# Gated cross-attention followed by a gated top-4 mixture-of-experts feed-forward layer

A Trainium2 kernel in raw Bass, and a series of changes to it. Each change is traced through the code, then its result is given.

Each engine runs its own program, and counting semaphores are what order the engines against one another. `steps` walks the 64 batches as a software pipeline, from step -1 to step 65: the tensor engine forms logits, transposes and products in PSUM, the vector engine masks, reduces and normalises, the scalar engine takes exponentials and copies PSUM to SBUF, and gpsimd multiplies the exponentials by the `fside` factors. Most per-batch buffers have two slots chosen by the parity of the batch, and the waits name absolute counts such as `t + 1`. Then 16 groups of four batches pass through 16 blocks of experts each, with fp16 high and low parts feeding the matmuls. The sync engine loads inputs ahead of use and stores each finished group.

## The inputs

The reference program's inputs, by name, type and shape:

~~~text
x: float32 [64, 128, 128]
ctx_1024: float32 [64, 77, 128]
fside_BxSxS2_0: float32 [64, 128, 77]
mask_BxSxS2_ik1: int32 [64, 128, 77]
g_xattn: float32 [1]
g_ffn: float32 [1]
L0_xattn_wq_k: float32 [128, 128]
L0_xattn_wq_b: float32 [128]
L0_xattn_wk_k: float32 [128, 128]
L0_xattn_wk_b: float32 [128]
L0_xattn_wv_k: float32 [128, 128]
L0_xattn_wv_b: float32 [128]
L0_xattn_wo_k: float32 [128, 128]
L0_xattn_wo_b: float32 [128]
L0_ffn_expert_sel: float32 [32, 128]
L0_ffn_keys: float32 [32, 128, 64]
L0_ffn_values: float32 [32, 64, 128]
~~~

## The kernel

This version passes the check below. Parts that the changes do not touch are left out, as marked.

~~~python
from contextlib import ExitStack
import numpy as np
import concourse.bass as bass
from concourse import mybir
F32 = mybir.dt.float32
F16 = mybir.dt.float16
BF16 = mybir.dt.bfloat16
I32 = mybir.dt.int32
ALU = mybir.AluOpType
ACT = mybir.ActivationFunctionType
AX = mybir.AxisListType
ABSMAX = bass.bass_isa.ReduceOp.absmax
P = 128
B, S, D = 64, 128, 128
KEYS = 77
H, DH = 16, 8
QUADS = 4
KMAIN = 64
KREM = KEYS - KMAIN
HALF = H // 2
EXPERTS, FE, TOP = 32, 64, 4
BLOCKS = EXPERTS * FE // P
TILES = 4
GROUPS = B // TILES
GT = TILES * P
UNROLL = 4
LAG = 4
X_CUTS = [0, 8, 36, 64]
MAIN_STEP = P + 2 * DH
REM_STEP = P + HALF * DH
EPS = 1e-5
HIDDEN_SHIFT = 2.0 ** -5
SCALED_EXP = 12
LEAST_EXP = 20
EXP_MASK = 0x7F800000
CHUNKS = [("rem", 0), ("main", 0), ("main", 1), ("main", 2),
          ("main", 3), ("rem", 1), ("main", 4), ("main", 5),
          ("main", 6), ("main", 7)]
SETS = [CHUNKS[0:4], CHUNKS[4:8], CHUNKS[8:10]]
def build(nc, x, ctx_in, fside, mask, g_xattn, g_ffn, wq, bq, wk, bk, wv, bv, wo, bo,
          expert_sel, keys, values, ident_c, headmask_c, remmask_c, gatesel_c, restart_c, out):
    with ExitStack() as stack:
        def sb(name, shape, dt=F32):
            return stack.enter_context(nc.sbuf_tensor(name, shape, dt))
        def sem(name):
            return stack.enter_context(nc.semaphore(name))
        def sems(name, n):
            return [sem(f"{name}{i}") for i in range(n)]
        ps = stack.enter_context(nc.psum_tensor("ps", [P, 8, 512], F32))
# ... lines 50 to 110 left out
        gT = sb("gT", [96, 2, GT], BF16)
        relu_u = sb("relu_u", [P, 2, GT])
        hid = sb("hid", [P, LAG, GT])
        hid_hi, hid_lo = sb("hid_hi", [P, LAG, GT], F16), sb("hid_lo", [P, LAG, GT], F16)
        yT, y_out = sb("yT", [P, GT]), sb("y_out", [P, 2, TILES, D])
        weights_in, small_in = sem("weights_in"), sem("small_in")
        x_in = sems("x_in", len(X_CUTS) - 1)
        experts_in = sem("experts_in")
        zeroed, tanh_done, gated_w = sem("zeroed"), sem("tanh_done"), sem("gated_w")
        bn1_ready = sem("bn1_ready")
        ctx_ld, g_ld, mask_ld = sems("ctx_ld", 2), sems("g_ld", 2), sems("mask_ld", 2)
        negm_ready, xn_ready = sem("negm_ready"), sem("xn_ready")
        ct_done, ct_copied, proj_done = sem("ct_done"), sem("ct_copied"), sem("proj_done")
        q_ready, k_copied, v_copied = sem("q_ready"), sem("k_copied"), sem("v_copied")
        kblk_ready, vmain_ready = sem("kblk_ready"), sem("vmain_ready")
        vremm_ready, vrem_ready = sem("vremm_ready"), sem("vrem_ready")
        lg_done, lg_masked = sems("lg_done", QUADS), sems("lg_masked", QUADS)
        max_ready = sems("max_ready", 2)
        shifted, exp_done = sem("shifted"), sems("exp_done", 2)
        sumb_ready, rsum_ready = sem("sumb_ready"), sem("rsum_ready")
        w_ready = sems("w_ready", 2)
        pt_done, pt_copied = sems("pt_done", 3), sems("pt_copied", 3)
        rexp_ready, pv_done, oT_ready = sem("rexp_ready"), sem("pv_done"), sem("oT_ready")
        r_done, xb_ready, x1_ready = sem("r_done"), sem("xb_ready"), sem("x1_ready")
        bn2_ready = sem("bn2_ready")
        var_ready, root_done, rstd_ready = sems("var_ready", 4), sems("root_done", 4), sems("rstd_ready", 4)
        sel_split, scaled_ready, keys_split = sem("sel_split"), sem("scaled_ready"), sem("keys_split")
        magn_ready, magn_shared, exp_ready = sem("magn_ready"), sem("magn_shared"), sem("exp_ready")
        scale_ready, unscale_ready, yscale_ready = sem("scale_ready"), sem("unscale_ready"), sem("yscale_ready")
        x2_ready, xt_done, xhi_ready, xlo_ready = sem("x2_ready"), sem("xt_done"), sem("xhi_ready"), sem("xlo_ready")
        sel_done, egate_ready, gate_steps = sem("sel_done"), sem("egate_ready"), sem("gate_steps")
        gparts_ready, gt_done, gt_ready = sem("gparts_ready"), sem("gt_done"), sem("gt_ready")
        u_done, gb_done, relu_done, hid_ready = sem("u_done"), sem("gb_done"), sem("relu_done"), sem("hid_ready")
        hhi_ready, hlo_ready, down_done = sem("hhi_ready"), sem("hlo_ready"), sem("down_done")
        y_copied, yt_done, y_ready = sem("y_copied"), sem("yt_done"), sem("y_ready")
        stored = sems("stored", 2)
        gate_rest, identb_ready = sem("gate_rest"), sem("identb_ready")
        GATE_STEPS = 12
        def after(eng, semaphore, n):
            if not (isinstance(n, int) and n <= 0):
                eng.wait_ge(semaphore, n)
        def batch(t):
            return 0 <= t < B if isinstance(t, int) else True
        def group(i):
            return 0 <= i < GROUPS if isinstance(i, int) else True
        def steps(eng, step, extra=lambda t: None):
            for t in range(-1, UNROLL):
                step(t, t % 2, lambda d: (t + d) // 2 + 1)
                extra(t)
            with eng.Fori(1, B // UNROLL - 1) as i:
                for j in range(UNROLL):
                    step(i * UNROLL + j, j % 2, lambda d: i * (UNROLL // 2) + ((j + d) // 2 + 1))
            for t in range(B - UNROLL, B + 2):
                step(t, t % 2, lambda d: (t + d) // 2 + 1)
                extra(t)
        def bodies(eng, body):
            body(0, 0)
            with eng.Fori(0, GROUPS // 2 - 1) as k:
                body(k * 2 + 1, 1)
                body(k * 2 + 2, 0)
            body(GROUPS - 1, 1)
        block = stack.enter_context(nc.Block())
        @block.sync
        def _(sp):
            sp.dma_start(x_all[:, 0:X_CUTS[1], :], x[:, 0:X_CUTS[1], :]).then_inc(x_in[0], 16)
            for dst, src in ((ident, ident_c), (wq_sb, wq), (wk_sb, wk), (wv_sb, wv), (wo_sb, wo),
                             (remmask, remmask_c), (headmask, headmask_c)):
                sp.dma_start(dst[:], src).then_inc(weights_in, 16)
            column = lambda v: v.rearrange("(d a) -> d a", a=1)
            everywhere = lambda v, m: v.rearrange("(a d) -> a d", a=1).broadcast_to([P, m])
            sp.dma_start(bias_q[:], column(bq)).then_inc(small_in, 16)
            sp.dma_start(bias_k[:], column(bk)).then_inc(small_in, 16)
            sp.dma_start(bv_rows[:], everywhere(bv, D)).then_inc(small_in, 16)
            sp.dma_start(bo_rows[:], everywhere(bo, D)).then_inc(small_in, 16)
            sp.dma_start(gates_in[:, 0:1], everywhere(g_xattn, 1)).then_inc(small_in, 16)
            sp.dma_start(gates_in[:, 1:2], everywhere(g_ffn, 1)).then_inc(small_in, 16)
            def load(t, p):
                row = bass.ds(t, 1)
                if isinstance(t, int) and t == 0:
                    sp.wait_ge(zeroed, 1)
                after(sp, ct_done, t - 1)
                src = ctx_in[row, 0:KMAIN, :].rearrange("o k d -> (o k) d")
                sp.dma_start(ctx_main[0:KMAIN, p, :], src).then_inc(ctx_ld[p], 16)
                sp.dma_start(ctx_main[KMAIN:P, p, :], src).then_inc(ctx_ld[p], 16)
                src = ctx_in[row, KMAIN:KEYS, :].broadcast_to([HALF, KREM, D])
                sp.dma_start(ctx_rem[0:HALF * KREM, p, :], src).then_inc(ctx_ld[p], 16)
                after(sp, negm_ready, t - 1)
                sp.dma_start(mask_in[:, p, :], mask[row].rearrange("o s k -> (o s) k")).then_inc(mask_ld[p], 16)
                after(sp, w_ready[1], t - 1)
                sp.dma_start(prob_g[:, p, :], fside[row].rearrange("o s k -> (o s) k")).then_inc(g_ld[p], 16)
            load(0, 0)
            load(1, 1)
            for c in range(1, len(X_CUTS) - 1):
                cut = slice(X_CUTS[c], X_CUTS[c + 1])
                sp.dma_start(x_all[:, cut, :], x[:, cut, :]).then_inc(x_in[c], 16)
            for dst, src in ((keys_raw, keys), (values_raw, values), (selT, expert_sel), (restart, restart_c),
                             (gatesel_f, gatesel_c)):
                sp.dma_start(dst[:], src).then_inc(experts_in, 16)
            load(2, 0)
            load(3, 1)
            with sp.Fori(1, B // UNROLL) as i:
                for j in range(UNROLL):
                    load(i * UNROLL + j, j % 2)
            outr = out.rearrange("(g j) s d -> s g j d", j=TILES)
            with sp.Fori(0, GROUPS // 2) as k:
                for p in range(2):
                    sp.wait_ge(y_ready, k * 2 + (p + 1))
                    sp.dma_start(outr[:, bass.ds(k * 2 + p, 1)].rearrange("s g j d -> s (g j) d"),
                                 y_out[:, p]).then_inc(stored[p], 16)
            for p in range(2):
                sp.wait_ge(stored[p], 16 * (GROUPS // 2))
        @block.tensor
        def _(pe):
            pe.wait_ge(weights_in, 16 * 7)
            def step(t, p, used):
                q = 1 - p
                if batch(t):
                    pe.wait_ge(q_ready, t + 1)
                    pe.wait_ge(kblk_ready, t + 1)
                def logits(r):
                    if r >= 2:
                        pe.wait_ge(lg_masked[r - 2], t + 1)
                    else:
                        after(pe, lg_masked[r + 2], t)
                    rows = slice(32 * r, 32 * r + 32)
                    pe.matmul(ps[:, bank_lg[r % 2], 0:4 * KEYS], qT[rows, p, :],
                              kblk[rows, p].rearrange("p a b -> p (a b)"),
                              start=True, stop=True).then_inc(lg_done[r], 1)
                def turn(n, u):
                    pe.wait_ge(w_ready[0], u + 1)
                    if n > 0:
                        pe.wait_ge(w_ready[1], u + 1)
                    after(pe, pt_copied[n], u)
                    for c, (kind, m) in enumerate(SETS[n]):
                        src = wrem[:, q, m, :] if kind == "rem" else \
                            wmain[:, q, 2 * m:2 * m + 2, :].rearrange("p a b -> p (a b)")
                        last = pe.transpose(ps[:, bank_pt[n], c * P:(c + 1) * P], src, ident[:])
                    last.then_inc(pt_done[n], 1)
                if batch(t):
                    logits(0)
                    logits(1)
                if batch(t - 1):
                    turn(0, t - 1)
                if batch(t - 2):
                    pe.wait_ge(oT_ready, t - 1)
                    pe.wait_ge(gated_w, 3)
                    pe.matmul(ps[:, bank_o, 2 * P:3 * P], oT[:], wo_g[:], start=True, stop=True).then_inc(r_done, 1)
                if batch(t):
                    logits(2)
                    logits(3)
                if batch(t + 1) or batch(t - 1):
# ... lines 262 to 269 left out
                    if batch(t - 1):
                        pe.wait_ge(rexp_ready, t)
                        last = pe.transpose(o[:, 3 * P:4 * P], rexp[:].rearrange("p h d -> p (h d)"), ident[:])
                    last.then_inc(ct_done, 1)
                if batch(t - 1):
                    turn(1, t - 1)
                    turn(2, t - 1)
                if batch(t + 1):
                    pe.wait_ge(ct_copied, t + 2)
                    after(pe, v_copied, t + 1)
                    xT, kT = ct[:, q, 0:P], ct[:, q, P + KMAIN:P + KMAIN + KEYS]
# ... lines 281 to 286 left out
                if batch(t - 1):
# ... lines 288 to 290 left out
                    for n in range(3):
                        pe.wait_ge(pt_copied[n], t)
                        for c, (kind, m) in enumerate(SETS[n]):
                            lhsT = vrem[:, q, m * P:(m + 1) * P] if kind == "rem" else vmain[:, q, m * P:(m + 1) * P]
                            last = pe.matmul(ps[:, bank_o, 0:P], lhsT, wT[:, q, 4 * n + c, :],
                                             start=(n == 0 and c == 0), stop=(4 * n + c == len(CHUNKS) - 1))
                    last.then_inc(pv_done, 1)
            def turn_x(i):
                pe.wait_ge(x2_ready, i + 1)
                if isinstance(i, int) and i == 0:
                    pe.wait_ge(v_copied, B)
                after(pe, y_ready, i - 2)
                for j in range(TILES):
                    last = pe.transpose(ps[:, bank_xy, j * P:(j + 1) * P], x2[:, j, :], ident[:])
                last.then_inc(xt_done, 1)
# ... lines 306 to 359 left out
            def turn_y(i):
                pe.wait_ge(y_copied, i + 1)
                pe.wait_ge(xlo_ready, min(i + 3, GROUPS) if isinstance(i, int) else i + 3)
                after(pe, y_ready, i)
                for j in range(TILES):
                    last = pe.transpose(ps[:, bank_xy, j * P:(j + 1) * P], yT[:, j * P:(j + 1) * P], ident[:])
                last.then_inc(yt_done, 1)
            def body(i, p):
                pe.wait_ge(gt_ready, i + 1)
                for f in range(BLOCKS):
                    up(i, f, p)
                    if f >= LAG:
                        down(i, f - LAG, p)
                    elif group(i - 1):
                        down(i - 1, BLOCKS + f - LAG, 1 - p)
                    if f == 8 and group(i - 1):
                        turn_y(i - 1)
                    if group(i + 1):
                        if f == 2:
                            turn_x(i + 1)
                        if f == 6:
                            select(i + 1, 1 - p)
                        if f == 14:
                            turn_g(i + 1)
            def extra(t):
                if t == B:
                    turn_x(0)
                    select(0, 0)
                if t == B + 1:
                    turn_g(0)
# ... lines 390 to 395 left out
        def _(act):
            def root(n, first, last):
                act.wait_ge(var_ready[n], 7)
                act.activation(norm_tmp[:, 5, first:last], norm_tmp[:, 4, first:last], ACT.Sqrt).then_inc(root_done[n], 1)
            act.wait_ge(small_in, 16 * 6)
            act.activation(gates_tanh[:], gates_in[:], ACT.Tanh).then_inc(tanh_done, 1)
            act.activation(bias_qs[:], bias_q[:], ACT.Copy, scale=DH ** -0.5).then_inc(tanh_done, 1)
            root(0, X_CUTS[0], X_CUTS[1])
            act.wait_ge(tanh_done, 2)
            def step(t, p, used):
                q = 1 - p
                def copy_set(n, u):
                    act.wait_ge(pt_done[n], u + 1)
                    after(act, pv_done, u - 1)
                    w = len(SETS[n]) * P
                    act.copy(wT[:, q, 4 * n:4 * n + len(SETS[n]), :].rearrange("p c k -> p (c k)"),
                             ps[:, bank_pt[n], 0:w]).then_inc(pt_copied[n], 1)
                def exponentials(first, last):
                    for h in range(first, last):
                        v = act.activation(soft[:, p, h, :], soft[:, p, h, :], ACT.Exp,
                                           bias=negmax[:, p, h:h + 1], accum_out=sums[:, p, h:h + 1])
                    if last == HALF:
                        v.then_inc(exp_done[0], 1)
                if batch(t - 1):
                    copy_set(0, t - 1)
                    act.wait_ge(rsum_ready, t)
                    after(act, ct_done, t + 1)
                    act.copy(rexp[:], rsum[:, q, :, None].broadcast_to([P, H, DH])).then_inc(rexp_ready, 1)
                if batch(t + 1) or batch(t - 1):
                    act.wait_ge(ct_done, t + 2)
                    after(act, proj_done, t)
                    after(act, oT_ready, t - 2)
                    cols = slice(0 if batch(t + 1) else 3 * P, 4 * P if batch(t - 1) else 3 * P)
                    act.copy(ct[:, q, cols], ps[:, bank_ct, cols]).then_inc(ct_copied, 1)
                if batch(t):
                    act.wait_ge(max_ready[0], t + 1)
                    after(act, rsum_ready, t - 1)
                    exponentials(0, HALF // 2)
                if batch(t - 1):
                    copy_set(1, t - 1)
                    copy_set(2, t - 1)
                if batch(t):
                    exponentials(HALF // 2, HALF)
                if batch(t + 1):
                    act.wait_ge(proj_done, t + 2)
                    after(act, lg_done[3], t)
                    act.activation(qT[:, q, :], ps[:, bank_proj, 0:P], ACT.Identity, scale=DH ** -0.5,
                                   bias=bias_qs[:, 0:1]).then_inc(q_ready, 1)
                    after(act, kblk_ready, t)
                    act.activation(kv[:, q, 0:KEYS], ps[:, bank_proj, P:P + KEYS], ACT.Identity,
                                   bias=bias_k[:, 0:1]).then_inc(k_copied, 1)
                    after(act, vmain_ready, t)
                    after(act, vremm_ready, t)
                    act.copy(kv[:, q, KEYS:], ps[:, bank_proj, P + KEYS:P + KEYS + 2 * P]).then_inc(v_copied, 1)
                if batch(t):
                    act.wait_ge(shifted, t + 1)
                    o = soft[:, p, HALF:H, :].rearrange("p h k -> p (h k)")
                    act.activation(o, o, ACT.Exp).then_inc(exp_done[1], 1)
            def copy_x(i, p):
                act.wait_ge(xt_done, i + 1)
                after(act, u_done, (i - 1) * BLOCKS + 1)
                act.copy(x2_hi[:, p, :], ps[:, bank_xy, :]).then_inc(xhi_ready, 1)
            def gate_exp(i):
                act.wait_ge(sel_done, i + 1)
                after(act, gate_steps, (i - 1) * GATE_STEPS + 1)
                act.activation(egate[:].rearrange("p j e -> p (j e)"), ps[:, bank_sg, 0:TILES * EXPERTS],
                               ACT.Exp, scale=neg_unscale_sel[:, 0:1]).then_inc(egate_ready, 1)
            def copy_g(i, p):
                act.wait_ge(gt_done, i + 1)
                after(act, gb_done, (i - 1) * BLOCKS + 1)
                act.copy(gT[:, p, :], ps[0:96, bank_sg, 0:GT // 2].bitcast(BF16)).then_inc(gt_ready, 1)
            def relu(i, f):
                n = i * BLOCKS + f
                act.wait_ge(u_done, n + 1)
                after(act, hid_ready, n - 1)
                act.activation(relu_u[:, f % 2, :], ps[:, bank_u[f % 2], :], ACT.Relu).then_inc(relu_done, 1)
            def high(i, f):
                n = i * BLOCKS + f
                act.wait_ge(hid_ready, n + 1)
                after(act, down_done, n - LAG + 1)
                act.copy(hid_hi[:, f % LAG, :], hid[:, f % LAG, :]).then_inc(hhi_ready, 1)
            def copy_y(i, p):
                act.wait_ge(down_done, (i + 1) * BLOCKS)
                after(act, yt_done, i)
                act.activation(yT[:], ps[:, bank_y[p], :], ACT.Copy, scale=y_scale[:, 1:2]).then_inc(y_copied, 1)
            def body(i, p):
                for f in range(BLOCKS):
                    relu(i, f)
                    if f > 0:
                        high(i, f - 1)
                    elif group(i - 1):
                        high(i - 1, BLOCKS - 1)
                    if f == 5 and group(i - 1):
                        copy_y(i - 1, 1 - p)
                    if isinstance(i, int) and i == 0 and f == 1:
                        root(3, B // 2, B)
                    if group(i + 1):
                        if f == 3:
                            copy_x(i + 1, 1 - p)
                        if f == 7:
                            gate_exp(i + 1)
                        if f == 14:
                            copy_g(i + 1, 1 - p)
            def extra(t):
                if t == UNROLL - 2:
                    root(1, X_CUTS[1], B)
                if t == B - 1:
                    root(2, 0, B // 2)
                if t == B:
                    copy_x(0, 0)
                if t == B + 1:
                    act.wait_ge(unscale_ready, 2)
                    gate_exp(0)
                    copy_g(0, 0)
                    act.wait_ge(yscale_ready, 2)
            steps(act, step, extra)
            bodies(act, body)
            high(GROUPS - 1, BLOCKS - 1)
            copy_y(GROUPS - 1, 1)
        @block.vector
        def _(dve):
            dve.memset(ctx_rem[96:P], 0.0).then_inc(zeroed, 1)
            dve.memset(wrem[:], 0.0).then_inc(zeroed, 1)
            dve.memset(vmain[:], 0.0).then_inc(zeroed, 1)
            dve.memset(vrem[:], 0.0).then_inc(zeroed, 1)
            def token_stats(first, last):
                n = 4
                with dve.Fori(0, (last - first) // n) as k:
                    for j in range(n):
                        b = bass.ds(k * n + (first + j), 1)
                        dve.bn_stats(bn1[:, b, :].rearrange("p o d -> p (o d)"),
                                     x_all[:, b, :].rearrange("p o d -> p (o d)")).then_inc(bn1_ready, 1)
            def variance(n, bn, mean, first, last):
                cut, done = slice(first, last), var_ready[n]
                mean_sum, mean_diff, sq_sum, sq_diff, var_eps = (norm_tmp[:, k, cut] for k in range(5))
                me, qe, mo, qo = (bn[:, cut, k] for k in (1, 2, 4, 5))
                dve.tensor_tensor(mean_sum, me, mo, ALU.add).then_inc(done, 1)
                dve.tensor_tensor(mean_diff, me, mo, ALU.subtract).then_inc(done, 1)
                dve.tensor_tensor(sq_sum, qe, qo, ALU.add).then_inc(done, 1)
                dve.wait_ge(done, 1)
                dve.tensor_scalar(mean[:, cut], mean_sum, 0.5, None, ALU.mult).then_inc(done, 1)
                dve.wait_ge(done, 2)
                dve.scalar_tensor_tensor(sq_diff, mean_diff, 0.25, mean_diff, ALU.mult, ALU.mult).then_inc(done, 1)
                dve.wait_ge(done, 5)
                dve.scalar_tensor_tensor(var_eps, sq_sum, 1.0 / D, sq_diff, ALU.mult, ALU.add).then_inc(done, 1)
                dve.wait_ge(done, 6)
                dve.tensor_scalar(var_eps, var_eps, EPS, None, ALU.add).then_inc(done, 1)
            def rstd(n, out, first, last):
                cut, ready = slice(first, last), rstd_ready[n]
                var_eps, root, y, z = (norm_tmp[:, k, cut] for k in range(4, 8))
                dve.wait_ge(root_done[n], 1)
                dve.reciprocal(y, root).then_inc(ready, 1)
                dve.wait_ge(ready, 1)
                dve.tensor_tensor(z, y, y, ALU.mult).then_inc(ready, 1)
                dve.wait_ge(ready, 2)
                dve.tensor_tensor(z, z, var_eps, ALU.mult).then_inc(ready, 1)
                dve.wait_ge(ready, 3)
                dve.tensor_scalar(z, z, -0.5, 1.5, ALU.mult, ALU.add).then_inc(ready, 1)
                dve.wait_ge(ready, 4)
                dve.tensor_tensor(out[:, cut], y, z, ALU.mult).then_inc(ready, 1)
                dve.wait_ge(ready, 5)
            dve.wait_ge(x_in[0], 16)
            token_stats(X_CUTS[0], X_CUTS[1])
            dve.wait_ge(bn1_ready, X_CUTS[1])
            variance(0, bn1, mean1, X_CUTS[0], X_CUTS[1])
            dve.wait_ge(weights_in, 16 * 7)
            dve.wait_ge(small_in, 16 * 6)
            dve.wait_ge(tanh_done, 1)
            dve.tensor_scalar(wo_g[:], wo_sb[:], gates_tanh[:, 0:1], None, ALU.mult).then_inc(gated_w, 1)
            dve.tensor_scalar(bo_g[:], bo_rows[:], gates_tanh[:, 0:1], None, ALU.mult).then_inc(gated_w, 1)
            dve.tensor_tensor(bv_rem[:], bv_rows[:], remmask[:], ALU.mult).then_inc(gated_w, 1)
            rstd(0, rstd1, X_CUTS[0], X_CUTS[1])
            dve.wait_ge(zeroed, 4)
            def step(t, p, used):
                q = 1 - p
                def masked(r):
                    dve.wait_ge(lg_done[r], t + 1)
                    dve.tensor_tensor(soft[:, p, 4 * r:4 * r + 4, :],
                                      ps[:, bank_lg[r % 2], 0:4 * KEYS].rearrange("p (h k) -> p h k", h=4),
                                      negm[:, p, None, :].broadcast_to([P, 4, KEYS]), ALU.add).then_inc(lg_masked[r], 1)
                def negated_max(m):
                    dve.wait_ge(lg_masked[2 * m + 1], t + 1)
                    dve.tensor_reduce(negmax[:, p, HALF * m:HALF * m + HALF], soft[:, p, HALF * m:HALF * m + HALF, :],
                                      AX.X, ALU.max, negate=True).then_inc(max_ready[m], 1)
                if batch(t - 2):
                    dve.wait_ge(pv_done, t - 1)
                    dve.wait_ge(ct_copied, t + 1)
                    after(dve, r_done, t - 2)
                    dve.tensor_tensor(oT[:], ps[:, bank_o, 0:P], ct[:, p, 3 * P:4 * P], ALU.mult).then_inc(oT_ready, 1)
                if batch(t):
                    dve.wait_ge(negm_ready, t + 1)
                    after(dve, w_ready[1], t - 1)
                    masked(0)
                if batch(t - 1):
                    dve.wait_ge(exp_done[1], t)
                    dve.tensor_reduce(sums[:, q, HALF:H], soft[:, q, HALF:H, :], AX.X, ALU.add).then_inc(sumb_ready, 1)
                if batch(t):
                    masked(1)
                if batch(t + 1):
                    after(dve, ct_done, t)
                    b = bass.ds(t + 1, 1)
                    dve.tensor_scalar(xn[:, q, :], x_all[:, b, :].rearrange("p o d -> p (o d)"), mean1[:, b], rstd1[:, b],
                                      ALU.subtract, ALU.mult).then_inc(xn_ready, 1)
                if batch(t - 1):
                    dve.wait_ge(sumb_ready, t)
                    dve.wait_ge(exp_done[0], t)
                    after(dve, rexp_ready, t - 2)
                    dve.reciprocal(rsum[:, q, :], sums[:, q, :]).then_inc(rsum_ready, 1)
                if batch(t):
                    after(dve, exp_done[0], t - 1)
                    negated_max(0)
                if batch(t - 2):
                    b = bass.ds(t - 2, 1)
                    dve.wait_ge(r_done, t - 1)
                    dve.wait_ge(xb_ready, t - 1)
                    dve.tensor_tensor(x_all[:, b, :].rearrange("p o d -> p (o d)"), ps[:, bank_o, 2 * P:3 * P], xb[:, p, :],
                                      ALU.add).then_inc(x1_ready, 1)
                if batch(t):
                    masked(2)
# ... lines 615 to 622 left out
                if batch(t):
                    dve.wait_ge(max_ready[1], t + 1)
                    dve.tensor_tensor(soft[:, p, HALF:H, :], soft[:, p, HALF:H, :],
                                      negmax[:, p, HALF:H, None].broadcast_to([P, HALF, KEYS]), ALU.add).then_inc(shifted, 1)
                if batch(t):
                    after(dve, pv_done, t - 1)
# ... lines 629 to 635 left out
                    after(dve, vrem_ready, t - 1)
                    dve.tensor_tensor(vrem_m[:, p, :], kv[:, p, KEYS + P:KEYS + 2 * P], remmask[:], ALU.mult).then_inc(vremm_ready, 1)
                if batch(t + 1):
                    dve.wait_ge(k_copied, t + 2)
                    after(dve, lg_done[3], t)
                    dve.tensor_tensor(kblk[:, q], kv[:, q, None, 0:KEYS].broadcast_to([P, 4, KEYS]),
                                      headmask[:, :, None].broadcast_to([P, 4, KEYS]), ALU.mult).then_inc(kblk_ready, 1)
            def scales():
                dve.wait_ge(experts_in, 16 * 5)
                for n, src in enumerate((keys_raw, values_raw, selT)):
                    dve.tensor_reduce(magn[:, n:n + 1], src[:], AX.X, ALU.max,
                                      apply_absolute_value=True).then_inc(magn_ready, 1)
            def more_scales():
                dve.wait_ge(magn_shared, 1)
                dve.tensor_scalar(magn_exp[:], magn_all[:].bitcast(I32), EXP_MASK, None, ALU.bitwise_and).then_inc(exp_ready, 1)
                dve.wait_ge(exp_ready, 1)
                dve.tensor_scalar(magn_exp[:], magn_exp[:], float(LEAST_EXP << 23), None, ALU.max).then_inc(exp_ready, 1)
                dve.wait_ge(exp_ready, 2)
                dve.tensor_scalar(scale_w[:].bitcast(I32), magn_exp[:], -1.0, float((254 + SCALED_EXP) << 23),
# ... lines 655 to 667 left out
            def normed(i):
                after(dve, xt_done, i)
                for j in range(TILES):
                    b = bass.ds(i * TILES + j, 1)
                    v = dve.tensor_scalar(x2[:, j, :], x_all[:, b, :].rearrange("p o d -> p (o d)"), mean2[:, b],
                                          rstd2[:, b], ALU.subtract, ALU.mult)
                v.then_inc(x2_ready, 1)
            def low_x(i, p):
                dve.wait_ge(xhi_ready, i + 1)
                after(dve, u_done, (i - 1) * BLOCKS + 1)
                dve.tensor_tensor(x2_lo[:, p, :], ps[:, bank_xy, :], x2_hi[:, p, :], ALU.subtract).then_inc(xlo_ready, 1)
            def chain(i, k):
                dve.wait_ge(gate_steps, i * GATE_STEPS + k)
            def gates(i):
                dve.wait_ge(egate_ready, i + 1)
                dve.tensor_scalar(dgate[:], egate[:], 1.0, None, ALU.add).then_inc(gate_steps, 1)
                chain(i, 1)
                dve.reciprocal(gate[:], dgate[:]).then_inc(gate_steps, 1)
                chain(i, 2)
# ... lines 687 to 721 left out
            def hidden(i, f):
                n = i * BLOCKS + f
                dve.wait_ge(relu_done, n + 1)
                dve.wait_ge(gb_done, n + 1)
                after(dve, hlo_ready, n - LAG + 1)
                dve.tensor_tensor(hid[:, f % LAG, :], relu_u[:, f % 2, :], ps[:, bank_g[f % 2], :],
                                  ALU.mult).then_inc(hid_ready, 1)
            def residual(i, p, uses):
                dve.wait_ge(yt_done, i + 1)
                after(dve, stored[p], uses * 16)
                dve.tensor_tensor(y_out[:, p], ps[:, bank_xy, :].rearrange("p (j d) -> p j d", j=TILES),
                                  x_all[:, bass.ds(i * TILES, TILES), :], ALU.add).then_inc(y_ready, 1)
            def body(i, p, uses):
                for f in range(BLOCKS):
                    hidden(i, f)
                    if f == 10 and group(i - 1):
                        residual(i - 1, 1 - p, uses)
                    if isinstance(i, int) and i == 0 and f == 3:
                        rstd(3, rstd2, B // 2, B)
                    if group(i + 1):
                        if f == 0:
                            normed(i + 1)
                        if f == 3:
                            low_x(i + 1, 1 - p)
                        if f == 7:
                            gates(i + 1)
                        if f == 8:
                            gates_top(i + 1)
                        if f == 9:
                            gates_more(i + 1)
                        if f == 11:
                            split_gates(i + 1)
            def extra(t):
                if t == -1:
                    dve.wait_ge(x_in[1], 16)
                    token_stats(X_CUTS[1], X_CUTS[2])
                if t == 0:
                    dve.wait_ge(x_in[2], 16)
                    token_stats(X_CUTS[2], X_CUTS[3])
                    dve.wait_ge(bn1_ready, B)
                if t == 1:
                    variance(1, bn1, mean1, X_CUTS[1], B)
                    scales()
                if t == 3:
                    rstd(1, rstd1, X_CUTS[1], B)
                    more_scales()
                if t == B - 2:
                    dve.wait_ge(bn2_ready, B // 2)
                    variance(2, bn2, mean2, 0, B // 2)
                if t == B:
                    rstd(2, rstd2, 0, B // 2)
                    normed(0)
                    low_x(0, 0)
                if t == B + 1:
                    gates(0)
                    gates_top(0)
                    gates_more(0)
                    split_gates(0)
                    dve.wait_ge(bn2_ready, B)
                    variance(3, bn2, mean2, B // 2, B)
            steps(dve, step, extra)
            body(0, 0, 0)
            body(1, 1, 0)
            body(2, 0, 0)
            with dve.Fori(1, GROUPS // 2 - 1) as k:
                body(k * 2 + 1, 1, k)
                body(k * 2 + 2, 0, k)
            body(GROUPS - 1, 1, GROUPS // 2 - 1)
            residual(GROUPS - 1, 1, GROUPS // 2 - 1)
        @block.gpsimd
        def _(pool):
            pool.wait_ge(zeroed, 4)
            pool.wait_ge(weights_in, 16 * 7)
            pool.tensor_copy(identb[:], ident[:]).then_inc(identb_ready, 1)
            pool.wait_ge(gated_w, 3)
            def step(t, p, used):
                q = 1 - p
                def weights(m, u, up, uses):
                    hs = slice(HALF * m, HALF * m + HALF)
                    pool.wait_ge(exp_done[m], u + 1)
                    pool.wait_ge(g_ld[up], uses * 16)
                    after(pool, pt_done[2], u - 1)
                    pool.tensor_tensor(wmain[:, up, hs, :], soft[:, up, hs, 0:KMAIN],
                                       prob_g[:, up, None, 0:KMAIN].broadcast_to([P, HALF, KMAIN]), ALU.mult)
                    pool.tensor_tensor(wrem[:, up, m, 0:HALF * KREM].rearrange("p (h k) -> p h k", h=HALF),
                                       soft[:, up, hs, KMAIN:KEYS],
                                       prob_g[:, up, None, KMAIN:KEYS].broadcast_to([P, HALF, KREM]), ALU.mult).then_inc(w_ready[m], 1)
                if batch(t + 1):
                    pool.wait_ge(mask_ld[q], used(1) * 16)
                    after(pool, lg_masked[3], t)
                if batch(t - 1):
                    weights(1, t - 1, q, used(-1))
                if batch(t + 1):
                    pool.tensor_scalar(negm[:, q, :], mask_in[:, q, :], -1.0, 1e9, ALU.add, ALU.mult).then_inc(negm_ready, 1)
                if batch(t - 2):
                    after(pool, x1_ready, t - 3)
                    pool.tensor_tensor(xb[:, p, :], x_all[:, bass.ds(t - 2, 1), :].rearrange("p o d -> p (o d)"), bo_g[:],
                                       ALU.add).then_inc(xb_ready, 1)
                if batch(t):
                    weights(0, t, p, used(0))
                    pool.wait_ge(vremm_ready, t + 1)
                    after(pool, pv_done, t - 1)
                    halves = lambda v: v.rearrange("p (m w) -> p m w", m=2)
                    pool.tensor_tensor(halves(vrem[:, p, :])[:, :, 0:HALF * DH], halves(vrem_m[:, p, :]), halves(bv_rem[:]),
                                       ALU.add).then_inc(vrem_ready, 1)
            def split_weights(i, cut):
                pairs = ((0, keys_raw, keys_hi, keys_lo), (1, values_raw, values_hi, values_lo))
                for n, src, hi, lo in pairs:
                    scale = scale_w[:, n:n + 1].broadcast_to([P, P])
                    pool.tensor_tensor(hi[:, cut], src[:, cut], scale, ALU.mult)
                    pool.tensor_tensor(scaled[:, n, :], src[:, cut], scale, ALU.mult).then_inc(scaled_ready, 1)
                pool.wait_ge(scaled_ready, i * 2 + 2)
                for n, src, hi, lo in pairs:
                    v = pool.tensor_tensor(lo[:, cut], scaled[:, n, :], hi[:, cut], ALU.subtract)
                v.then_inc(keys_split, 1)
            def body(i, p):
                for f in range(BLOCKS):
                    n = i * BLOCKS + f
                    pool.wait_ge(hid_ready, n + 1)
                    pool.wait_ge(hhi_ready, n + 1)
                    after(pool, down_done, n - LAG + 1)
                    pool.tensor_tensor(hid_lo[:, f % LAG, :], hid[:, f % LAG, :], hid_hi[:, f % LAG, :],
                                       ALU.subtract).then_inc(hlo_ready, 1)
            def extra(t):
                if t == 1:
                    pool.wait_ge(experts_in, 16 * 5)
                    pool.tensor_copy(gatesel[:], gatesel_f[:, :, None].broadcast_to([96, EXPERTS, FE])).then_inc(identb_ready, 1)
                if t == 2:
                    pool.wait_ge(magn_ready, 3)
                    pool.partition_all_reduce(magn_all[:], magn[:], P, ABSMAX).then_inc(magn_shared, 1)
                if t == 3:
                    pool.wait_ge(scale_ready, 1)
            for t in range(-1, UNROLL):
                step(t, t % 2, lambda d: (t + d) // 2 + 1)
                extra(t)
            split_weights(0, slice(0, P))
# ... lines 858 to 867 left out
_INS = ["x", "ctx_1024", "fside_BxSxS2_0", "mask_BxSxS2_ik1", "g_xattn", "g_ffn",
        "L0_xattn_wq_k", "L0_xattn_wq_b", "L0_xattn_wk_k", "L0_xattn_wk_b", "L0_xattn_wv_k", "L0_xattn_wv_b",
        "L0_xattn_wo_k", "L0_xattn_wo_b", "L0_ffn_expert_sel", "L0_ffn_keys", "L0_ffn_values"]
def shape_constants():
    part, col = np.arange(P)[:, None], np.arange(P)[None, :]
    headmask = (part % 32 // DH == np.arange(4)[None, :]).astype(np.float32)
    remmask = (part // KREM == col // DH % HALF).astype(np.float32)
    gatesel = ((np.arange(96)[:, None] % EXPERTS == np.arange(EXPERTS)[None, :]) * HIDDEN_SHIFT).astype(np.float32)
    restart = np.broadcast_to((col % EXPERTS != 0), (P, P)).astype(np.float32)
    return {"c_ident": np.eye(P, dtype=np.float32), "c_headmask": headmask, "c_remmask": remmask,
            "c_gatesel": gatesel, "c_restart": np.ascontiguousarray(restart)}
def kernel(**inputs):
# ... lines 880 to 888 left out
    args = [nc.dram_tensor(n, a.shape, mybir.dt.from_np(a.dtype), kind="ExternalInput").ap() for n, a in arrays.items()]
    out = nc.dram_tensor("out_0", (B, S, D), F32, kind="ExternalOutput").ap()
# ... lines 891 to 894 left out
~~~

## The check

Each version is built for the chip and then run in the instruction-level simulator with its race detector on. The run must end, and the outputs must be finite and agree with the reference within bounds. A version can fail by a data race (a PSUM bank conflict among them), a semaphore race, a deadlock, NaN or inf, wrong values, a read of memory that it has not written, or a refusal by the build. The simulator fills memory that was never written with NaN and refuses most reads of bytes that still belong to an earlier tile.

## Change 1, to the kernel above

~~~diff
--- before.py
+++ after.py
@@ -164,8 +164,9 @@
                 step(t, t % 2, lambda d: (t + d) // 2 + 1)
                 extra(t)
         def bodies(eng, body):
-            body(0, 0)
-            with eng.Fori(0, GROUPS // 2 - 1) as k:
+            for i in range(3):
+                body(i, i % 2)
+            with eng.Fori(1, GROUPS // 2 - 1) as k:
                 body(k * 2 + 1, 1)
                 body(k * 2 + 2, 0)
             body(GROUPS - 1, 1)
@@ -246,6 +247,15 @@
                             wmain[:, q, 2 * m:2 * m + 2, :].rearrange("p a b -> p (a b)")
                         last = pe.transpose(ps[:, bank_pt[n], c * P:(c + 1) * P], src, ident[:])
                     last.then_inc(pt_done[n], 1)
+                def heads(u, sets):
+                    for n in sets:
+                        pe.wait_ge(pt_copied[n], u + 1)
+                        for c, (kind, m) in enumerate(SETS[n]):
+                            lhsT = vrem[:, p, m * P:(m + 1) * P] if kind == "rem" else vmain[:, p, m * P:(m + 1) * P]
+                            last = pe.matmul(ps[:, bank_o, 0:P], lhsT, wT[:, p, 4 * n + c, :],
+                                             start=(n == 0 and c == 0), stop=(4 * n + c == len(CHUNKS) - 1))
+                    if n == len(SETS) - 1:
+                        last.then_inc(pv_done, 1)
                 if batch(t):
                     logits(0)
                     logits(1)
@@ -451,6 +461,12 @@
                     act.wait_ge(shifted, t + 1)
                     o = soft[:, p, HALF:H, :].rearrange("p h k -> p (h k)")
                     act.activation(o, o, ACT.Exp).then_inc(exp_done[1], 1)
+                if batch(t - 1):
+                    act.wait_ge(rsum_ready, t)
+                    after(act, ct_done, t + 2)
+                    act.copy(rexp[:], rsum[:, q, :, None].broadcast_to([P, H, DH])).then_inc(rexp_ready, 1)
+                    for n in range(3):
+                        copy_set(n, t - 1)
             def copy_x(i, p):
                 act.wait_ge(xt_done, i + 1)
                 after(act, u_done, (i - 1) * BLOCKS + 1)
@@ -577,25 +593,23 @@
                     dve.wait_ge(lg_masked[2 * m + 1], t + 1)
                     dve.tensor_reduce(negmax[:, p, HALF * m:HALF * m + HALF], soft[:, p, HALF * m:HALF * m + HALF, :],
                                       AX.X, ALU.max, negate=True).then_inc(max_ready[m], 1)
-                if batch(t - 2):
-                    dve.wait_ge(pv_done, t - 1)
-                    dve.wait_ge(ct_copied, t + 1)
-                    after(dve, r_done, t - 2)
-                    dve.tensor_tensor(oT[:], ps[:, bank_o, 0:P], ct[:, p, 3 * P:4 * P], ALU.mult).then_inc(oT_ready, 1)
-                if batch(t):
-                    dve.wait_ge(negm_ready, t + 1)
-                    after(dve, w_ready[1], t - 1)
-                    masked(0)
-                if batch(t - 1):
-                    dve.wait_ge(exp_done[1], t)
-                    dve.tensor_reduce(sums[:, q, HALF:H], soft[:, q, HALF:H, :], AX.X, ALU.add).then_inc(sumb_ready, 1)
-                if batch(t):
-                    masked(1)
                 if batch(t + 1):
                     after(dve, ct_done, t)
                     b = bass.ds(t + 1, 1)
                     dve.tensor_scalar(xn[:, q, :], x_all[:, b, :].rearrange("p o d -> p (o d)"), mean1[:, b], rstd1[:, b],
                                       ALU.subtract, ALU.mult).then_inc(xn_ready, 1)
+                if batch(t):
+                    dve.wait_ge(negm_ready, t + 1)
+                    after(dve, w_ready[1], t - 1)
+                    masked(0)
+                    masked(1)
+                if batch(t - 1):
+                    dve.wait_ge(exp_done[1], t)
+                    dve.tensor_reduce(sums[:, q, HALF:H], soft[:, q, HALF:H, :], AX.X, ALU.add).then_inc(sumb_ready, 1)
+                if batch(t):
+                    after(dve, exp_done[0], t - 1)
+                    negated_max(0)
+                    masked(2)
                 if batch(t - 1):
                     dve.wait_ge(sumb_ready, t)
                     dve.wait_ge(exp_done[0], t)
~~~

The change peels three groups in `bodies`, defines a tensor helper `heads`, adds a second `rexp` and `copy_set` block on the scalar engine, and removes or reorders vector work, including the `oT` multiply. Two things are to be checked: whether every wait on `oT_ready` still has a matching increment, and whether `rexp_ready`, `pt_copied`, `lg_masked` and `max_ready` still count once per batch.

The removed vector block held the multiply that ends in `.then_inc(oT_ready, 1)`, while `pe.wait_ge(oT_ready, t - 1)` stays in the tensor program. That wait loses its increment, but it first asks for 1 in step 2. The added scalar block, which repeats the `rexp` copy and the three `copy_set` calls, needs `batch(t - 1)` and so begins in step 1.

The added vector lines call `negated_max(0)` and `masked(2)`, and the old calls of both remain below. In step 0 `batch(t - 1)` is false, so the order begins `masked(0)`, `masked(1)`, `negated_max(0)`, `masked(2)`, `negated_max(0)`. Both reductions write `negmax[:, 0, 0:8]`, and both wait only for `lg_masked[1]` at 1, which `masked(1)` raised before either.

The second waits for nothing that the first raises, so two writes of `negmax` are unordered: a data race in step 0, ahead of the faults of steps 1 and 2. The first also lifts `max_ready[0]` to 1, which releases exponentials that may overwrite `soft` while the second reduction reads it.

Verdict: it fails with a data race.

Result: the version failed with a data race.

~~~text
RaceCondition: Single-core race (core 0)
WRITE(negmax) without proper synchronization with prior op WRITE(negmax) which is DVE instruction #61, but this WRITE is only synchronized with DVE instructions through #60.
Prior Instruction I-3867 : DVE TensorReduce wait:S[lg_masked1]>=1 out=[dt.float32@negmax_set:[[32, 128], [1, 8]]] in=[dt.float32@soft_set:[[2464, 128], [77, 8], [1, 77]]] op=AluOpType.max axis=AxisListType.X negate=True  update:S[max_ready0]++1
Current Instruction I-3871 : DVE TensorReduce wait:S[lg_masked1]>=1 out=[dt.float32@negmax_set:[[32, 128], [1, 8]]] in=[dt.float32@soft_set:[[2464, 128], [77, 8], [1, 77]]] op=AluOpType.max axis=AxisListType.X negate=True  update:S[max_ready0]++1
~~~

## Change 2, to the kernel above

~~~diff
--- before.py
+++ after.py
@@ -117,7 +117,8 @@
         x_in = sems("x_in", len(X_CUTS) - 1)
         experts_in = sem("experts_in")
         zeroed, tanh_done, gated_w = sem("zeroed"), sem("tanh_done"), sem("gated_w")
-        bn1_ready = sem("bn1_ready")
+        bn1_ready, var1_ready, var2_ready = sem("bn1_ready"), sem("var1_ready"), sem("var2_ready")
+        sqrt1_done, rstd1_ready = sem("sqrt1_done"), sem("rstd1_ready")
         ctx_ld, g_ld, mask_ld = sems("ctx_ld", 2), sems("g_ld", 2), sems("mask_ld", 2)
         negm_ready, xn_ready = sem("negm_ready"), sem("xn_ready")
         ct_done, ct_copied, proj_done = sem("ct_done"), sem("ct_copied"), sem("proj_done")
@@ -128,7 +129,7 @@
         max_ready = sems("max_ready", 2)
         shifted, exp_done = sem("shifted"), sems("exp_done", 2)
         sumb_ready, rsum_ready = sem("sumb_ready"), sem("rsum_ready")
-        w_ready = sems("w_ready", 2)
+        wmain_ready, w_ready = sems("wmain_ready", 2), sems("w_ready", 2)
         pt_done, pt_copied = sems("pt_done", 3), sems("pt_copied", 3)
         rexp_ready, pv_done, oT_ready = sem("rexp_ready"), sem("pv_done"), sem("oT_ready")
         r_done, xb_ready, x1_ready = sem("r_done"), sem("xb_ready"), sem("x1_ready")
@@ -137,6 +138,8 @@
         sel_split, scaled_ready, keys_split = sem("sel_split"), sem("scaled_ready"), sem("keys_split")
         magn_ready, magn_shared, exp_ready = sem("magn_ready"), sem("magn_shared"), sem("exp_ready")
         scale_ready, unscale_ready, yscale_ready = sem("scale_ready"), sem("unscale_ready"), sem("yscale_ready")
+        selT_done, selT_ready, split_hi, split_lo = sem("selT_done"), sem("selT_ready"), sem("split_hi"), sem("split_lo")
+        sqrt2_done, rstd2_ready = sem("sqrt2_done"), sem("rstd2_ready")
         x2_ready, xt_done, xhi_ready, xlo_ready = sem("x2_ready"), sem("xt_done"), sem("xhi_ready"), sem("xlo_ready")
         sel_done, egate_ready, gate_steps = sem("sel_done"), sem("egate_ready"), sem("gate_steps")
         gparts_ready, gt_done, gt_ready = sem("gparts_ready"), sem("gt_done"), sem("gt_ready")
@@ -517,7 +520,6 @@
             dve.memset(ctx_rem[96:P], 0.0).then_inc(zeroed, 1)
             dve.memset(wrem[:], 0.0).then_inc(zeroed, 1)
             dve.memset(vmain[:], 0.0).then_inc(zeroed, 1)
-            dve.memset(vrem[:], 0.0).then_inc(zeroed, 1)
             def token_stats(first, last):
                 n = 4
                 with dve.Fori(0, (last - first) // n) as k:
@@ -565,7 +567,7 @@
             dve.tensor_scalar(bo_g[:], bo_rows[:], gates_tanh[:, 0:1], None, ALU.mult).then_inc(gated_w, 1)
             dve.tensor_tensor(bv_rem[:], bv_rows[:], remmask[:], ALU.mult).then_inc(gated_w, 1)
             rstd(0, rstd1, X_CUTS[0], X_CUTS[1])
-            dve.wait_ge(zeroed, 4)
+            dve.wait_ge(zeroed, 3)
             def step(t, p, used):
                 q = 1 - p
                 def masked(r):
@@ -790,9 +792,11 @@
             residual(GROUPS - 1, 1, GROUPS // 2 - 1)
         @block.gpsimd
         def _(pool):
-            pool.wait_ge(zeroed, 4)
+            pool.wait_ge(zeroed, 3)
             pool.wait_ge(weights_in, 16 * 7)
             pool.tensor_copy(identb[:], ident[:]).then_inc(identb_ready, 1)
+            pool.wait_ge(experts_in, 16 * 5)
+            pool.tensor_copy(gatesel[:], gatesel_f[:, :, None].broadcast_to([96, EXPERTS, FE])).then_inc(identb_ready, 1)
             pool.wait_ge(gated_w, 3)
             def step(t, p, used):
                 q = 1 - p
@@ -843,9 +847,6 @@
                     pool.tensor_tensor(hid_lo[:, f % LAG, :], hid[:, f % LAG, :], hid_hi[:, f % LAG, :],
                                        ALU.subtract).then_inc(hlo_ready, 1)
             def extra(t):
-                if t == 1:
-                    pool.wait_ge(experts_in, 16 * 5)
-                    pool.tensor_copy(gatesel[:], gatesel_f[:, :, None].broadcast_to([96, EXPERTS, FE])).then_inc(identb_ready, 1)
                 if t == 2:
                     pool.wait_ge(magn_ready, 3)
                     pool.partition_all_reduce(magn_all[:], magn[:], P, ABSMAX).then_inc(magn_shared, 1)
~~~

The change removes the memset of `vrem`, lowers two waits on `zeroed` to 3, declares further semaphores and moves the `gatesel` copy to the start of the gpsimd program. Two things are to be checked: whether gpsimd's early wait on `experts_in` can be met before gpsimd does any later work, and whether every `vrem` column that the tensor engine reads has been written.

The sync program issues five DMAs on `experts_in`, 16 each, which makes the 80 that gpsimd awaits. Ahead of them stand `load(0, 0)` and `load(1, 1)`, whose `after` counts are -1 and 0 and therefore omitted, and one wait for `zeroed` at 1, met by the first memset. The first sync wait on gpsimd, `negm_ready` in `load(2, 0)`, comes after the five. The early wait can be met, and `zeroed` reaches 3 with three memsets.

For `vrem`, gpsimd writes `halves(vrem[:, p, :])[:, :, 0:HALF * DH]`: 64 columns in each of two halves, 128 per parity. The tensor engine reads `vrem[:, q, m * P:(m + 1) * P]` for `m` 0 and 1, which is 256 columns per parity. The removed memset had filled the rest.

In step 1, with `q` 0, the first product takes chunk `("rem", 0)`, columns 0 to 127. gpsimd wrote 0 to 63 of them, so 64 to 127 are read unwritten. Columns of `lhsT` become output partitions, so on a chip stray bytes would enter partitions 64 to 127 of `bank_o`.

Verdict: it reads memory that it has not written, or goes out of bounds.

Result: the version read memory that it had not written, or went out of bounds.

~~~text
RuntimeError: Attempt to read data for sbuf tensor vrem (id: 64) accessed memory that's partially uninitialized
~~~

## Change 3, to the kernel above

~~~diff
--- before.py
+++ after.py
@@ -430,20 +430,15 @@
                 if batch(t):
                     act.wait_ge(max_ready[0], t + 1)
                     after(act, rsum_ready, t - 1)
-                    exponentials(0, HALF // 2)
-                if batch(t - 1):
-                    copy_set(1, t - 1)
-                    copy_set(2, t - 1)
-                if batch(t):
-                    exponentials(HALF // 2, HALF)
+                    exponentials(0, HALF)
                 if batch(t + 1):
                     act.wait_ge(proj_done, t + 2)
+                    after(act, kblk_ready, t)
+                    act.activation(kv[:, q, 0:KEYS], ps[:, bank_proj, P:P + KEYS], ACT.Identity,
+                                   bias=bias_k[:, 0:1]).then_inc(k_copied, 1)
                     after(act, lg_done[3], t)
                     act.activation(qT[:, q, :], ps[:, bank_proj, 0:P], ACT.Identity, scale=DH ** -0.5,
                                    bias=bias_qs[:, 0:1]).then_inc(q_ready, 1)
-                    after(act, kblk_ready, t)
-                    act.activation(kv[:, q, 0:KEYS], ps[:, bank_proj, P:P + KEYS], ACT.Identity,
-                                   bias=bias_k[:, 0:1]).then_inc(k_copied, 1)
                     after(act, vmain_ready, t)
                     after(act, vremm_ready, t)
                     act.copy(kv[:, q, KEYS:], ps[:, bank_proj, P + KEYS:P + KEYS + 2 * P]).then_inc(v_copied, 1)
~~~

The change merges the two `exponentials` calls into one, drops the `copy_set(1, t - 1)` and `copy_set(2, t - 1)` calls between them, and issues the `kv` key copy before the `qT` copy. Two things are to be checked: whether the new order keeps the waits guarding `qT` and `kv` satisfiable, and whether `pt_copied[1]` and `pt_copied[2]` reach the values the tensor engine awaits.

Both copies read `bank_proj` after `proj_done` reaches `t + 2`, a wait that still precedes them. The `kv` copy waits for `kblk_ready` at `t`, raised by a multiply in vector step `t - 2`. The `qT` copy waits for `lg_done[3]` at `t`, raised by logits of batch `t - 1`, whose `q_ready` and `kblk_ready` come from step `t - 2`. Neither depends on the other copy of the same step, so the swap is harmless. The merged `exponentials(0, HALF)` still adds to `exp_done[0]` once.

`copy_set` adds to `pt_copied[n]`, and only the call with `n` 0 is kept. In step 1 the tensor engine finishes its three `turn` calls and projections, passes `pt_copied[0]` at 1, then waits for `pt_copied[1]` at 1. It stays 0.

The tensor engine therefore never reaches `turn(0, 1)` in step 2, and `pt_done[0]` stays 1. The scalar engine opens step 2 with `copy_set(0, 1)`, which needs 2. Without its exponentials of batch 2, gpsimd cannot raise `w_ready[1]` to 3, on which `load(4, 0)` waits. The vector engine waits for `pv_done` at 1. All engines are stopped.

Verdict: it deadlocks.

Result: the version deadlocked.

~~~text
DeadlockException: Deadlock detected!
simulate(): machine quiescent with 30 timeline(s) still parked — deadlock:
  The program has branches, so an instruction said to be still to come may never run.
  Core 0: PE is stuck at I-288 (Matmult, kernel.py:295): pt_copied1 (Sem149) is 0 and must be >= 1. Nothing found on this core adds to it.
  Core 0: SP is stuck at I-124 (DMACopy, kernel.py:200): w_ready1 (Sem144) is 2 and must be >= 3. PL I-4784 (TensorTensor, kernel.py:801) would add 1, but comes 11 instructions after I-4770, where PL is stuck; 9 more instructions would add to it.
  Core 0: ACT is stuck at I-1976 (TensorCopy, kernel.py:411): pt_done0 (Sem145) is 1 and must be >= 2. PE I-306 (Matmult, kernel.py:247) would add 1, but
~~~

## Change 4, to the kernel above

~~~diff
--- before.py
+++ after.py
@@ -117,7 +117,8 @@
         x_in = sems("x_in", len(X_CUTS) - 1)
         experts_in = sem("experts_in")
         zeroed, tanh_done, gated_w = sem("zeroed"), sem("tanh_done"), sem("gated_w")
-        bn1_ready = sem("bn1_ready")
+        bn1_ready, var1_ready, var2_ready = sem("bn1_ready"), sem("var1_ready"), sem("var2_ready")
+        sqrt1_done, rstd1_ready = sem("sqrt1_done"), sem("rstd1_ready")
         ctx_ld, g_ld, mask_ld = sems("ctx_ld", 2), sems("g_ld", 2), sems("mask_ld", 2)
         negm_ready, xn_ready = sem("negm_ready"), sem("xn_ready")
         ct_done, ct_copied, proj_done = sem("ct_done"), sem("ct_copied"), sem("proj_done")
@@ -128,7 +129,7 @@
         max_ready = sems("max_ready", 2)
         shifted, exp_done = sem("shifted"), sems("exp_done", 2)
         sumb_ready, rsum_ready = sem("sumb_ready"), sem("rsum_ready")
-        w_ready = sems("w_ready", 2)
+        wmain_ready, w_ready = sems("wmain_ready", 2), sems("w_ready", 2)
         pt_done, pt_copied = sems("pt_done", 3), sems("pt_copied", 3)
         rexp_ready, pv_done, oT_ready = sem("rexp_ready"), sem("pv_done"), sem("oT_ready")
         r_done, xb_ready, x1_ready = sem("r_done"), sem("xb_ready"), sem("x1_ready")
@@ -565,7 +566,7 @@
             dve.tensor_scalar(bo_g[:], bo_rows[:], gates_tanh[:, 0:1], None, ALU.mult).then_inc(gated_w, 1)
             dve.tensor_tensor(bv_rem[:], bv_rows[:], remmask[:], ALU.mult).then_inc(gated_w, 1)
             rstd(0, rstd1, X_CUTS[0], X_CUTS[1])
-            dve.wait_ge(zeroed, 4)
+            dve.wait_ge(zeroed, 3)
             def step(t, p, used):
                 q = 1 - p
                 def masked(r):
@@ -790,9 +791,11 @@
             residual(GROUPS - 1, 1, GROUPS // 2 - 1)
         @block.gpsimd
         def _(pool):
-            pool.wait_ge(zeroed, 4)
+            pool.wait_ge(zeroed, 3)
             pool.wait_ge(weights_in, 16 * 7)
             pool.tensor_copy(identb[:], ident[:]).then_inc(identb_ready, 1)
+            pool.wait_ge(experts_in, 16 * 5)
+            pool.tensor_copy(gatesel[:], gatesel_f[:, :, None].broadcast_to([96, EXPERTS, FE])).then_inc(identb_ready, 1)
             pool.wait_ge(gated_w, 3)
             def step(t, p, used):
                 q = 1 - p
@@ -827,9 +830,8 @@
             def split_weights(i, cut):
                 pairs = ((0, keys_raw, keys_hi, keys_lo), (1, values_raw, values_hi, values_lo))
                 for n, src, hi, lo in pairs:
-                    scale = scale_w[:, n:n + 1].broadcast_to([P, P])
-                    pool.tensor_tensor(hi[:, cut], src[:, cut], scale, ALU.mult)
-                    pool.tensor_tensor(scaled[:, n, :], src[:, cut], scale, ALU.mult).then_inc(scaled_ready, 1)
+                    pool.tensor_scalar(hi[:, cut], src[:, cut], scale_w[:, n:n + 1], None, ALU.mult)
+                    pool.tensor_scalar(scaled[:, n, :], src[:, cut], scale_w[:, n:n + 1], None, ALU.mult).then_inc(scaled_ready, 1)
                 pool.wait_ge(scaled_ready, i * 2 + 2)
                 for n, src, hi, lo in pairs:
                     v = pool.tensor_tensor(lo[:, cut], scaled[:, n, :], hi[:, cut], ALU.subtract)
@@ -843,9 +845,6 @@
                     pool.tensor_tensor(hid_lo[:, f % LAG, :], hid[:, f % LAG, :], hid_hi[:, f % LAG, :],
                                        ALU.subtract).then_inc(hlo_ready, 1)
             def extra(t):
-                if t == 1:
-                    pool.wait_ge(experts_in, 16 * 5)
-                    pool.tensor_copy(gatesel[:], gatesel_f[:, :, None].broadcast_to([96, EXPERTS, FE])).then_inc(identb_ready, 1)
                 if t == 2:
                     pool.wait_ge(magn_ready, 3)
                     pool.partition_all_reduce(magn_all[:], magn[:], P, ABSMAX).then_inc(magn_shared, 1)
~~~

The change lowers two waits on `zeroed` to 3 with four memsets kept, moves the `gatesel` copy into gpsimd's prologue, uses `tensor_scalar` in `split_weights`, and declares semaphores. Two things are to be checked: whether the `vrem` memset is ordered before gpsimd's writes and the tensor engine's reads of `vrem`, and whether the early `experts_in` wait can be met before gpsimd's later work.

The four memsets open the vector program, `vrem` last. The Trainium skill, on "PSUM — Partial Sum Buffer", states that the VectorE queue is strict FIFO, so a count of 3 stands for `ctx_rem`, `wrem` and `vmain`. After the `vrem` memset come eight `bn_stats`, which `dve.wait_ge(bn1_ready, X_CUTS[1])` awaits. gpsimd writes `vrem` only after `vremm_ready`, raised by a vector multiply later still. The tensor engine's first read waits for `pt_copied[0]`, which leads back through `pt_done[0]`, `w_ready[0]` and `exp_done[0]` to `max_ready[0]`, another later vector operation. The memset precedes both.

`experts_in` gets five DMAs of 16, the 80 awaited. Before them the sync engine waits only for `zeroed` at 1, because `load(0, 0)` and `load(1, 1)` have `after` counts of -1 and 0. Its first wait on gpsimd is in `load(2, 0)`, behind the five, so no circle forms. `identb_ready` still receives its two increments in the same order.

In `split_weights` the column `scale_w[:, n:n + 1]` multiplies each row by the value that the broadcast gave, and `scaled_ready` still gains 2 per call.

Verdict: it passes the check.

Result: the version passed the check.
